# A change to a kernel

A Trainium2 kernel in Tile. Each change is traced through the code before it is run; then its result is given, and at the end why.

## The inputs

From the reference program:

~~~python
kernel_name = 'mk_decoder_preln_d1_seqx_r4_360aa9'
~~~

The reference program's inputs, by name, type and shape:

~~~text
x: float32 [8, 112, 512]
ctx_2048: float32 [8, 375, 512]
L0_attn_Wqkv_w: float32 [1536, 512]
L0_attn_Wqkv_b: float32 [1536]
L0_xattn_ln_w: float32 [512]
L0_xattn_ln_b: float32 [512]
L0_xattn_wq: float32 [2048, 512]
L0_xattn_wq_scale: float32 []
L0_xattn_q_in_scale: float32 [512]
L0_xattn_wqx: float32 [2048, 512]
L0_xattn_wqx_scale: float32 []
L0_xattn_qx_in_scale: float32 [512]
L0_xattn_wk: float32 [1024, 512]
L0_xattn_wk_scale: float32 []
L0_xattn_k_in_scale: float32 [512]
L0_xattn_wv: float32 [1024, 512]
L0_xattn_wv_scale: float32 []
L0_xattn_v_in_scale: float32 [512]
L0_xattn_w_kv_x: float32 [2048, 512]
L0_xattn_qln_w: float32 [128]
L0_xattn_qln_b: float32 [128]
L0_xattn_kln_w: float32 [128]
L0_xattn_kln_b: float32 [128]
L0_xattn_qxln_w: float32 [128]
L0_xattn_qxln_b: float32 [128]
L0_xattn_kxln_w: float32 [128]
L0_xattn_kxln_b: float32 [128]
L0_xattn_wproj: float32 [512, 4096]
L0_xattn_proj_w_scale: float32 []
L0_xattn_proj_in_scale: float32 []
L0_xattn_proj_smooth: float32 [4096]
L0_ffn_w_gate_up: float32 [4096, 512]
L0_ffn_w_proj: float32 [512, 2048]
~~~

## The kernel

This version passes the check below. Parts that the changes do not touch are left out, as marked.

~~~python
from contextlib import ExitStack
import ml_dtypes
import numpy as np
import concourse.bass as bass
import concourse.tile as tile
from concourse import mybir
# ... lines 7 to 12 stand in the diff
ALU = mybir.AluOpType
AX = mybir.AxisListType
P = 128
B, S, H = 8, 112, 512
HB = B // 2
SH = HB * S
KC = H // P
SC, NJ, CJ = 375, 3, 125
LN_EPS = 1e-5
# ... lines 22 to 27 stand in the diff
def decoder_layer(
    ctx: ExitStack,
    tc: tile.TileContext,
    x: bass.AP,
    ctxT: bass.AP,
    vecs: bass.AP,
    vbias: bass.AP,
    rope: bass.AP,
    wqkv: bass.AP,
    wattn: bass.AP,
    wgu: bass.AP,
    wdown: bass.AP,
    out: bass.AP,
):
# ... lines 42 to 62 stand in the diff
        xs.append(t)
    for b in range(HB):
        nc.sync.dma_start(out=xs[b], in_=x[b])
    vec = const.tile([P, NV], F32, tag="vec", name="vec")
    nc.sync.dma_start(out=vec, in_=vecs)
    w_qk = [load_w(wqkv[0]), load_w(wqkv[1])]
    tab = const.tile([P, 4, S], F32, tag="tab", name="tab")
    nc.sync.dma_start(out=tab, in_=rope)
    for b in range(HB, B):
        nc.sync.dma_start(out=xs[b], in_=x[b])
    w_v = load_w(wqkv[2])
    vb = const.tile([S, H], F32, tag="vb", name="vb")
    nc.sync.dma_start(out=vb, in_=vbias.partition_broadcast(S))
    ident = const.tile([P, P], F32, tag="ident", name="ident")
    make_identity(nc, ident)
    mask = const.tile([S, S], F32, tag="mask", name="mask")
    make_causal_mask(nc, mask, -10000.0)
    expo = const.tile([P, 16], F32, tag="expo", name="expo")
    nc.gpsimd.memset(expo, -0.5)
    ones1 = const.tile([P, 1], F32, tag="ones1", name="ones1")
# ... lines 83 to 107 stand in the diff
        mv = sm(2)
# ... lines 109 to 148 stand in the diff
        a2 = st.enter_context(tc.tile_pool(name="a2", bufs=2))
        hT = a1.tile([P, KC, B * S], F32, tag="hT", name="hT")
        for half in range(2):
            hs = []
            for i in range(HB):
# ... lines 154 to 167 stand in the diff
                )
            qb = a2.tile([P, HB, S], F32, tag="qb", name=uid("qb"))
            nc.scalar.activation(
                qb.rearrange("p b s -> p (b s)"), pq[:, :SH], AF.Identity, bias=col(V_QKB + oc)
            )
            sw = a2.tile([P, HB, S], F32, tag="sw", name=uid("sw"))
# ... lines 174 to 176 left out
            t = 2 * (oc // 4)
            c = tab[:, t : t + 1, :].to_broadcast([P, HB, S])
            s = tab[:, t + 1 : t + 2, :].to_broadcast([P, HB, S])
            d = a1.tile([P, HB, S], F32, tag=f"qk{half}_{oc}", name=f"qk{half}_{oc}")
            nc.gpsimd.tensor_tensor(qb, qb, c, ALU.mult)
            nc.vector.tensor_tensor(sw, sw, s, ALU.mult)
            nc.gpsimd.tensor_tensor(d, qb, sw, ALU.add)
            qk[half, oc] = d
        def scores(b):
            half, i = divmod(b, HB)
            pv = ps()
            for k in range(KC):
# ... lines 189 to 195 stand in the diff
            v = a2.tile([S, 16, 33], F32, tag="v", name=uid("v"))
            nc.gpsimd.memset(v[:, :, 32:33], 1.0)
            nc.vector.tensor_tensor(
                v[:, :, 0:32],
                pv[:S, :].rearrange("p (h d) -> p h d", d=32),
                vb.rearrange("p (h d) -> p h d", d=32),
                ALU.add,
            )
            banks = [ps() for _ in range(4)]
            for oc in range(4):
                for r in range(4):
                    rows = slice(32 * r, 32 * r + 32)
                    nc.tensor.matmul(
                        banks[r][:S, oc * S : (oc + 1) * S],
                        lhsT=qk[half, oc][rows, i, :],
                        rhs=qk[half, 4 + oc][rows, i, :],
# ... lines 212 to 215 left out
            for r in range(4):
                p = a2.tile([S, 4, S], F32, tag="p", name=uid("p"), bufs=6)
                nc.vector.tensor_tensor(
                    p,
                    banks[r][:S, :SH].rearrange("p (h t) -> p h t", t=S),
                    mask.rearrange("p (o t) -> p o t", o=1).to_broadcast([S, 4, S]),
                    ALU.add,
                )
                nm = sm(4)
                nc.vector.tensor_reduce(nm[:S], p, AX.X, ALU.max, negate=True)
                nc.gpsimd.tensor_tensor(
                    p, p, nm[:S].rearrange("p (h o) -> p h o", o=1).to_broadcast([S, 4, S]), ALU.add
                )
                nc.scalar.activation(p, p, AF.Exp)
                ps_.append(p)
            return v, ps_
        def turned(b, v, ps_):
            pts = []
            for r in range(4):
                tp = ps()
                for oc in range(4):
                    nc.tensor.transpose(
                        tp[:S, oc * S : (oc + 1) * S], ps_[r][:, oc, :], ident[:S, :S]
                    )
                pt = a2.tile([S, 4, S], F32, tag="pt", name=uid("pt"), bufs=4)
                src = tp[:S, :SH].rearrange("p (h t) -> p h t", t=S)
                if r % 2:
                    nc.vector.tensor_copy(pt, src)
                else:
                    nc.scalar.copy(pt, src)
                pts.append(pt)
            return v, pts
        def attended(b, v, pts):
            for g in range(2):
                po = ps()
                for j in range(8):
                    h = 8 * g + j
                    nc.tensor.matmul(
                        po[:S, 33 * j : 33 * j + 33],
# ... lines 255 to 259 left out
                po3 = po[:S, : 8 * 33].rearrange("p (h d) -> p h d", d=33)
                ri = sm(8)
                ri3 = ri[:S].rearrange("p (h o) -> p h o", o=1)
                nc.vector.reciprocal(ri3, po3[:, :, 32:33])
                o = a2.tile([S, 8, 32], F32, tag="o", name=uid("o"))
                nc.vector.tensor_tensor(
                    o, po3[:, :, 0:32], ri3.to_broadcast([S, 8, 32]), ALU.mult
                )
                xg = xs[b][:, g * 256 : (g + 1) * 256]
                nc.gpsimd.tensor_tensor(xg, xg, o.rearrange("p h d -> p (h d)"), ALU.add)
# ... lines 270 to 278 stand in the diff
                attended(b - 1, *pts)
# ... lines 280 to 321 stand in the diff
                nc.tensor.transpose(
# ... lines 323 to 421 stand in the diff
                        pp[:S, j * S : (j + 1) * S],
                        lhsT=qT[:, j * S : (j + 1) * S],
                        rhs=kT[:, (j // 2) * S : (j // 2 + 1) * S],
# ... lines 425 to 452 stand in the diff
                        po[:, g * 2 * S : (g + 1) * 2 * S],
                        lhsT=v[:, g * P : (g + 1) * P],
                        rhs=pT[:, g * 2 * S : (g + 1) * 2 * S],
                        start=True,
# ... lines 457 to 497 stand in the diff
                    for j in range(NJ):
                        nc.tensor.transpose(
                            tp[:, j * CJ : (j + 1) * CJ],
# ... lines 501 to 513 stand in the diff
                        pp[:S, :SC],
                        lhsT=qT[:, j * S : (j + 1) * S],
                        rhs=kT[:, j // 2, :],
# ... lines 517 to 535 stand in the diff
                    for h in range(4):
                        nc.tensor.transpose(
                            tp[:CJ, h * S : (h + 1) * S],
                            p[:, h, j * CJ : (j + 1) * CJ],
                            ident[:S, :S],
# ... lines 541 to 547 stand in the diff
                        nc.tensor.matmul(
                            po[:, g * 2 * S : (g + 1) * 2 * S],
                            lhsT=vx[:, j, g * P : (g + 1) * P],
                            rhs=pT[:, j, g * 2 * S : (g + 1) * 2 * S],
                            start=(j == 0),
# ... lines 553 to 620 stand in the diff
        for blk in range(2):
            for half in range(2):
                cols = slice(half * SH, (half + 1) * SH)
                pair = []
# ... lines 625 to 643 stand in the diff
                    s2_ = f2.tile([P, SH], F32, tag="s2", name=uid("s2"))
                    nc.scalar.activation(s2_, d, AF.Square)
                    nc.gpsimd.tensor_tensor(sq[:, cols], sq[:, cols], s2_, ALU.add)
        if u % 2:
            if u + 1 < NU:
                wg = weights("gu", u + 1)
            last = u == NU - 1
            if last:
                pr = ps()
                for b in range(B):
# ... lines 654 to 656 left out
                        rhs=ones1,
                        start=True,
                        stop=True,
                    )
                rstd = rsqrt(pr[:S, 0:B], B, S, RMS_EPS, 1.0 / FF)
# ... lines 662 to 674 stand in the diff
                    nc.vector.tensor_tensor(ys[b], ys[b], po[:S, :], ALU.add)
                if last:
                    nc.vector.scalar_tensor_tensor(
                        ys[b], ys[b], rstd[:S, b : b + 1], xs[b], ALU.mult, ALU.add
                    )
                    nc.sync.dma_start(out=out[b], in_=ys[b])
def kernel(**inputs):
    import concourse.bacc as bacc
    from concourse.bass_utils import run_bass_kernel_spmd
    a = {k: np.asarray(v) for k, v in inputs.items()}
    def X(name):
# ... lines 686 to 688 left out
    def by_input(w):
        return w.reshape(-1, 512, KC, P).transpose(0, 3, 2, 1)
# ... lines 691 to 695 left out
    vecs = np.concatenate(
        [columns(qkvb[:1024]), columns(X("ln_w")), columns(X("ln_b"))]
        + [columns(X(n + "_in_scale")) for n in ("q", "k", "v", "qx")]
        + [columns(X(n)) for n in ("qln_w", "qln_b", "kln_w", "kln_b")]
        + [columns(X(n)) for n in ("qxln_w", "qxln_b", "kxln_w", "kxln_b")]
        + [columns(X("proj_smooth"))]
        + [
            np.broadcast_to(X(n).reshape(1, 1), (P, 1))
# ... lines 704 to 708 left out
    kv = by_input(beside(X("wk"), X("wv")))
    kvx = by_input(beside(X("w_kv_x")[:1024], X("w_kv_x")[1024:]))
    wattn = np.concatenate(
        [np.stack([wq, kv, wp[:4]], 1), np.stack([wqx, kvx, wp[4:]], 1)], 0
    )
    gu = a["L0_ffn_w_gate_up"]
# ... lines 715 to 743 left out
~~~

## The check

Each version is built for the chip and then run in the instruction-level simulator with its race detector on. The run must end, and the outputs must be finite and agree with the reference within bounds. A version can fail by a data race, a semaphore race, a deadlock, NaN or inf, wrong values, a read of memory that it has not written, or a refusal by the build. The simulator fills memory that was never written with NaN and refuses most reads of bytes that still belong to an earlier tile. Tile gives a tile its slot at its first write; tiles of one tag take their slots in the order in which the code first writes them, while other ready work may be reordered; a deadlock over slots is found when the kernel is built.

## Change 1, to the kernel above

~~~diff
--- before.py
+++ after.py
@@ -7,6 +7,7 @@
 from concourse._compat import with_exitstack
 from concourse.masks import make_causal_mask, make_identity
 F32 = mybir.dt.float32
+F32R = mybir.dt.float32r
 BF = mybir.dt.bfloat16
 U16 = mybir.dt.uint16
 AF = mybir.ActivationFunctionType
@@ -22,6 +23,7 @@
 RMS_EPS = float(2.0**-23)
 FF = 2048
 CLIP = float(np.float32(ml_dtypes.bfloat16(1e-8)))
+ISD = float(P) ** -0.5
 V_QKB, V_LNW, V_LNB, V_INS, V_HLN, V_SM, V_SC = 0, 8, 12, 16, 32, 40, 72
 NV = 78
 @with_exitstack
@@ -42,21 +44,29 @@
     nc = tc.nc
     const = ctx.enter_context(tc.tile_pool(name="const", bufs=1))
     xpool = ctx.enter_context(tc.tile_pool(name="x", bufs=1))
-    wpool = ctx.enter_context(tc.tile_pool(name="w", bufs=6))
+    wpool = ctx.enter_context(tc.tile_pool(name="w", bufs=12))
     small = ctx.enter_context(tc.tile_pool(name="small", bufs=6))
-    psum = ctx.enter_context(tc.tile_pool(name="psum", bufs=8, space=bass.MemoryType.PSUM))
+    banks8 = ctx.enter_context(ExitStack())
+    psum = banks8.enter_context(tc.tile_pool(name="psum", bufs=8, space=bass.MemoryType.PSUM))
+    attention = ctx.enter_context(ExitStack())
+    hlpool = attention.enter_context(tc.tile_pool(name="hl", bufs=32))
     count = [0]
     def uid(s):
         count[0] += 1
         return f"{s}_{count[0]}"
-    def ps():
-        return psum.tile([P, 512], F32, tag="ps", name=uid("ps"))
+    def ps(tag="ps", bufs=None):
+        return psum.tile([P, 512], F32, tag=tag, name=uid(tag), bufs=bufs)
+    def pa():
+        return ps("pa", 4)
     def sm(n, dt=F32):
         return small.tile([P, n], dt, tag=f"sm{n}", name=uid("sm"))
-    def load_w(src):
-        w = wpool.tile([P, KC, 512], F32, tag="w", name=uid("w"))
-        nc.sync.dma_start(out=w, in_=src)
-        return w
+    def load_w(src, pool=None, tag="w", bufs=None):
+        ws = []
+        for k in range(KC):
+            w = (pool or wpool).tile([P, 512], F32, tag=tag, name=uid(tag), bufs=bufs)
+            nc.sync.dma_start(out=w, in_=src[:, k, :])
+            ws.append(w)
+        return ws
     xs = []
     for b in range(B):
         t = xpool.tile([S, H], F32, tag=f"x{b}", name=f"x{b}")
@@ -83,25 +93,44 @@
     nc.gpsimd.memset(ones1, 1.0)
     gones = const.tile([P, P], BF, tag="gones", name="gones")
     nc.gpsimd.memset(gones, 0.0)
-    nc.gpsimd.memset(gones[0:64, 0:64], 1.0)
-    nc.gpsimd.memset(gones[64:128, 64:128], 1.0)
+    nc.gpsimd.memset(gones[0:64, 0:64], 1.0 / 128.0)
+    nc.gpsimd.memset(gones[64:128, 64:128], 1.0 / 128.0)
     rins = const.tile([P, 16], F32, tag="rins", name="rins")
     nc.vector.reciprocal(rins, vec[:, V_INS : V_INS + 16])
     rsm = const.tile([P, 32], F32, tag="rsm", name="rsm")
     nc.vector.reciprocal(rsm, vec[:, V_SM : V_SM + 32])
+    nc.vector.tensor_scalar_mul(rsm[:, 0:16], rsm[:, 0:16], vec[:, V_SC + 2 : V_SC + 3])
     psc = const.tile([P, 1], F32, tag="psc", name="psc")
     nc.vector.tensor_mul(psc, vec[:, V_SC + 5 : V_SC + 6], vec[:, V_SC + 4 : V_SC + 5])
+    epsc = const.tile([P, 4], F32, tag="epsc", name="epsc")
+    nc.vector.tensor_mul(epsc, vec[:, V_SC : V_SC + 4], vec[:, V_SC : V_SC + 4])
+    nc.vector.reciprocal(epsc, epsc)
+    nc.vector.tensor_scalar_mul(epsc, epsc, LN_EPS)
+    sgn = const.tile([P, 4], F32, tag="sgn", name="sgn")
+    nc.vector.tensor_scalar(sgn, vec[:, V_SC : V_SC + 4], 0.0, 2.0, ALU.is_ge, ALU.mult)
+    nc.vector.tensor_scalar_add(sgn, sgn, -1.0)
+    hln = const.tile([P, 8], F32, tag="hln", name="hln")
+    for i, (sg, f) in enumerate(((0, ISD), (None, ISD), (1, 1.0), (None, 1.0), (3, ISD), (None, ISD), (None, 1.0), (None, 1.0))):
+        v = vec[:, V_HLN + i : V_HLN + i + 1]
+        if sg is None:
+            nc.vector.tensor_scalar_mul(hln[:, i : i + 1], v, f)
+        else:
+            nc.vector.tensor_scalar(hln[:, i : i + 1], v, sgn[:, sg : sg + 1], f, ALU.mult, ALU.mult)
     def col(i):
         return vec[:, i : i + 1]
+    def hcol(i):
+        return hln[:, i : i + 1]
+    def power(ve, n, rows):
+        r = sm(n)
+        nc.gpsimd.tensor_tensor(r[:rows], ve[:rows], expo[:rows, :n], ALU.pow)
+        return r
     def rsqrt(var, n, rows, eps, scale=None):
         ve = sm(n)
         if scale is None:
             nc.vector.tensor_scalar_add(ve[:rows], var, eps)
         else:
             nc.vector.tensor_scalar(ve[:rows], var, scale, eps, ALU.mult, ALU.add)
-        r = sm(n)
-        nc.gpsimd.tensor_tensor(r[:rows], ve[:rows], expo[:rows, :n], ALU.pow)
-        return r
+        return power(ve, n, rows)
     def layernorm(dst, src):
         st = sm(6)
         nc.vector.bn_stats(st[:S], src)
@@ -109,40 +138,66 @@
         nc.vector.bn_aggr(mv[:S], st[:S])
         r = rsqrt(mv[:S, 1:2], 1, S, LN_EPS)
         nc.vector.tensor_scalar(dst, src, mv[:S, 0:1], r[:S], ALU.subtract, ALU.mult)
-    def head_norms(parts):
+    def head_stats(parts, groups):
         rows, n = parts[0].shape[0], len(parts)
         mv = small.tile([P, n, 2], F32, tag=f"mv{n}", name=uid("mv"))
         for i, a in enumerate(parts):
             st = sm(6)
             nc.vector.bn_stats(st[:rows], a)
             nc.vector.bn_aggr(mv[:rows, i, :], st[:rows])
-        r = rsqrt(mv[:rows, :, 1], n, rows, LN_EPS)
-        for i, a in enumerate(parts):
-            nc.vector.tensor_scalar(
-                a, a, mv[:rows, i, 0:1], r[:rows, i : i + 1], ALU.subtract, ALU.mult
-            )
-    def fp8_round(pool, y, dst, n, last):
-        y16 = pool.tile([P, n], BF, tag="f8y", name=uid("y16"))
-        nc.vector.tensor_scalar(y16, y, 448.0, -448.0, ALU.min, ALU.max)
-        pw = pool.tile([P, n], U16, tag="f8p", name=uid("pw"))
-        nc.vector.tensor_single_scalar(pw, y16.bitcast(U16), 0x7F80, ALU.bitwise_and)
+        ve = sm(n)
+        at = 0
+        for m, eps in groups:
+            eps = eps if isinstance(eps, float) else eps[:rows]
+            nc.vector.tensor_scalar_add(ve[:rows, at : at + m], mv[:rows, at : at + m, 1], eps)
+            at += m
+        r = power(ve, n, rows)
+        nm = sm(n)
+        nc.vector.scalar_tensor_tensor(nm[:rows], mv[:rows, :, 0], -1.0, r[:rows], ALU.mult, ALU.mult)
+        return r, nm
+    def normalise(dst, src, r, nm, i):
+        rows = src.shape[0]
+        nc.scalar.activation(
+            dst, src, AF.Identity, bias=nm[:rows, i : i + 1], scale=r[:rows, i : i + 1]
+        )
+    def fp8_round(pool, y16, dst, n, last):
         big = pool.tile([P, n], BF, tag="f8m", name=uid("big"))
-        nc.vector.tensor_scalar(big, pw.bitcast(BF), 2.0**-6, 1.5 * 2.0**20, ALU.max, ALU.mult)
+        nc.scalar.activation(big, y16, AF.Abs, scale=2.0**20)
+        nc.vector.tensor_scalar(y16, y16, 448.0, -448.0, ALU.min, ALU.max)
+        nc.vector.tensor_scalar(big, big, 448.0 * 2.0**20, 1.5 * 2.0**14, ALU.min, ALU.max)
         t = pool.tile([P, n], F32, tag="f8t", name=uid("f8t"))
         nc.gpsimd.tensor_tensor(t, y16, big, ALU.add)
         last.tensor_tensor(dst, t, big, ALU.subtract)
-    def transposed_half(src, half, dst, w=None, b=None):
+    def transposed_half(src, half, sink):
         for k in range(KC):
             tp = ps()
             for i in range(HB):
                 nc.tensor.transpose(
                     tp[:, i * S : (i + 1) * S], src[i][:, k * P : (k + 1) * P], ident[:S, :S]
                 )
-            d = dst[:, k, half * SH : (half + 1) * SH]
-            if w is None:
-                nc.scalar.copy(d, tp[:, :SH])
+            sink(k, tp[:, :SH])
+    raws, split = {}, {}
+    def load_step(s, what):
+        raws[s, what] = load_w(wattn[s, what])
+    def split_chunk(s, what, k):
+        w = raws[s, what][k]
+        hi = hlpool.tile([P, 512], F32R, tag="hl", name=uid("hi"))
+        lo = hlpool.tile([P, 512], F32R, tag="hl", name=uid("lo"))
+        if what == 2:
+            nc.scalar.copy(hi, w)
+            nc.gpsimd.tensor_tensor(lo, w, hi.bitcast(F32), ALU.subtract)
+        else:
+            if what == 0:
+                cuts = [(slice(0, 512), 0 if s < 4 else 3)]
             else:
-                nc.vector.tensor_scalar(d, tp[:, :SH], col(w + k), col(b + k), ALU.mult, ALU.add)
+                cuts = [(slice(0, 256), 1), (slice(256, 512), 2)]
+            for cut, m in cuts:
+                c = col(V_INS + 4 * m + k)
+                nc.scalar.activation(hi[:, cut], w[:, cut], AF.Copy, scale=c)
+                nc.vector.scalar_tensor_tensor(
+                    lo[:, cut], w[:, cut], c, hi[:, cut].bitcast(F32), ALU.mult, ALU.subtract
+                )
+        split.setdefault((s, what), []).append((hi, lo))
     HALVES = [(h % 32 + 16) % 32 for h in range(32)]
     with ExitStack() as st:
         a1 = st.enter_context(tc.tile_pool(name="a1", bufs=1))
@@ -154,14 +209,15 @@
                 h = a2.tile([S, H], F32, tag="h", name=uid("h"), bufs=4)
                 layernorm(h, xs[half * HB + i])
                 hs.append(h)
-            transposed_half(hs, half, hT)
+            cols = slice(half * SH, (half + 1) * SH)
+            transposed_half(hs, half, lambda k, tp: nc.scalar.copy(hT[:, k, cols], tp))
         qk = {}
         def project_qk(half, oc):
             pq = ps()
             for k in range(KC):
                 nc.tensor.matmul(
                     pq[:, :SH],
-                    lhsT=w_qk[oc // 4][:, k, (oc % 4) * P : (oc % 4 + 1) * P],
+                    lhsT=w_qk[oc // 4][k][:, (oc % 4) * P : (oc % 4 + 1) * P],
                     rhs=hT[:, k, half * SH : (half + 1) * SH],
                     start=(k == 0),
                     stop=(k == KC - 1),
@@ -189,7 +245,7 @@
                 nc.tensor.matmul(
                     pv[:S, :],
                     lhsT=hT[:, k, b * S : (b + 1) * S],
-                    rhs=w_v[:, k, :],
+                    rhs=w_v[k],
                     start=(k == 0),
                     stop=(k == KC - 1),
                 )
@@ -270,9 +326,15 @@
         for half in range(2):
             for oc in (0, 4, 1, 5, 2, 6, 3, 7):
                 project_qk(half, oc)
-        w_next = [load_w(wattn[0, j]) for j in range(3)]
+        load_step(0, 0)
+        load_step(0, 1)
         wait = None
         for b in range(B + 1):
+            if 3 <= b < 7:
+                split_chunk(0, 0, b - 3)
+                split_chunk(0, 1, b - 3)
+            elif b == 7:
+                load_step(0, 2)
             pts = turned(b - 1, *wait) if wait else None
             wait = scores(b) if b < B else None
             if pts:
@@ -280,42 +342,36 @@
     with ExitStack() as outer:
         q1 = outer.enter_context(tc.tile_pool(name="q1", bufs=1))
         w2 = outer.enter_context(tc.tile_pool(name="w2", bufs=2))
-        xqx = q1.tile([P, KC, B * S], F32, tag="xqx", name="xqx")
-        def project_out(b, w, cq):
+        xqx16 = q1.tile([P, KC, B * S], BF, tag="xqx16", name="xqx16")
+        def both(out_, lhsT, parts, cut, first, last):
+            for i, part in enumerate(parts):
+                nc.tensor.matmul(
+                    out_, lhsT=lhsT, rhs=part[:, cut], start=first and i == 0, stop=last and i == 1
+                )
+        def project_out(s, b, cq):
             po = ps()
             for j in range(4):
-                nc.tensor.matmul(
-                    po[:S, :],
-                    lhsT=cq[:, j * S : (j + 1) * S],
-                    rhs=w[2][:, j, :],
-                    start=(j == 0),
-                    stop=(j == 3),
-                )
+                both(po[:S, :], cq[:, j * S : (j + 1) * S], split[s, 2][j], slice(0, 512), j == 0, j == 3)
             nc.vector.scalar_tensor_tensor(xs[b], po[:S, :], psc[:S], xs[b], ALU.mult, ALU.add)
         def quantised(po, head):
-            y = w2.tile([P, 4, S], F32, tag="f8x", name=uid("y"))
+            y = w2.tile([P, 4, S], BF, tag="f8y", name=uid("y"))
             nc.vector.tensor_tensor(
                 y,
                 po[:, :SH].rearrange("p (h s) -> p h s", s=S),
                 rsm[:, head : head + 4].rearrange("p (h o) -> p h o", o=1).to_broadcast([P, 4, S]),
                 ALU.mult,
             )
-            cq = w2.tile([P, SH], F32, tag="cq", name=uid("cq"))
+            cq = w2.tile([P, SH], F32R, tag="cq", name=uid("cq"))
             fp8_round(w2, y.rearrange("p h s -> p (h s)"), cq, SH, nc.gpsimd)
             return cq
-        def project_q(b, w, xq, scale, pool):
-            pq = ps()
+        def project_q(s, b, xq):
+            pq = pa()
             for k in range(KC):
-                nc.tensor.matmul(
-                    pq[:S, :],
-                    lhsT=xq[:, k, b * S : (b + 1) * S],
-                    rhs=w[0][:, k, :],
-                    start=(k == 0),
-                    stop=(k == KC - 1),
-                )
-            q = pool.tile([S, 512], F32, tag="q", name=uid("q"))
-            nc.scalar.activation(q, pq[:S, :], AF.Identity, scale=vec[:S, scale : scale + 1])
-            return q
+                both(
+                    pq[:S, :], xq[:, k, b * S : (b + 1) * S], split[s, 0][k], slice(0, 512),
+                    k == 0, k == KC - 1,
+                )
+            return pq
         def turn_q(q, ln, pool):
             tp = ps()
             for j in range(4):
@@ -323,99 +379,104 @@
                     tp[:, j * S : (j + 1) * S], q[:, j * P : (j + 1) * P], ident[:S, :S]
                 )
             qT = pool.tile([P, SH], F32, tag="qT", name=uid("qT"))
-            nc.scalar.activation(qT, tp[:, :SH], AF.Identity, bias=col(ln + 1), scale=col(ln))
+            nc.scalar.activation(qT, tp[:, :SH], AF.Identity, bias=hcol(ln + 1), scale=hcol(ln))
             return qT
-        def run(first, stages, extra=None):
-            nonlocal w_next
-            project, turn, score, turn_p, attend = stages
-            items = [(c, b) for c in range(4) for b in range(B)]
+        def run(first, stages, extra, early):
+            project, normed, turn, score, weigh, turn_p, attend = stages
+            items = [(first + c, b) for c in range(4) for b in range(B)]
             n = len(items)
-            ws, st1, st2, st3 = {}, {}, {}, {}
+            at = {}
             for i in range(n + 3):
+                if i < n:
+                    s, b = items[i]
+                    extra(s, b)
+                    at[i] = project(s, b)
+                if 0 <= i - 3 < n:
+                    project_out(*items[i - 3], at.pop(i - 3))
+                if 0 <= i - 2 < n:
+                    t2 = turn_p(at[i - 2])
                 if 0 <= i - 1 < n:
-                    t1 = turn(*st1.pop(i - 1))
-                if i < n:
-                    c, b = items[i]
-                    if b == 0:
-                        ws[c] = w_next
-                    if b == 3 and first + c < 7:
-                        w_next = [load_w(wattn[first + c + 1, j]) for j in range(3)]
-                    st1[i] = project(b, ws[c])
-                    if extra:
-                        extra(c, b)
+                    t = turn(at[i - 1])
+                if i < n and early:
+                    at[i] = normed(at[i])
                 if 0 <= i - 2 < n:
-                    t2 = turn_p(*st2.pop(i - 2))
-                if 0 <= i - 3 < n:
-                    c, b = items[i - 3]
-                    project_out(b, ws[c], st3.pop(i - 3))
+                    at[i - 2] = quantised(attend(t2), 4 * items[i - 2][0])
                 if 0 <= i - 1 < n:
-                    st2[i - 1] = score(*t1)
-                if 0 <= i - 2 < n:
-                    po = attend(*t2)
-                    st3[i - 2] = quantised(po, 4 * (first + items[i - 2][0]))
-        def quantise(lnT, m, k, half, dst):
-            y = w2.tile([P, SH], F32, tag="f8x", name=uid("y"))
-            src = lnT[:, k, half * SH : (half + 1) * SH]
-            nc.vector.tensor_scalar_mul(y, src, rins[:, 4 * m + k : 4 * m + k + 1])
-            r = w2.tile([P, SH], F32, tag="f8r", name=uid("f8r"))
-            fp8_round(w2, y, r, SH, nc.vector)
-            nc.scalar.activation(
-                dst[:, k, half * SH : (half + 1) * SH], r, AF.Copy, scale=col(V_INS + 4 * m + k)
-            )
+                    at[i - 1] = weigh(score(t))
+                if i < n and not early:
+                    at[i] = normed(at[i])
         with ExitStack() as st:
             s1 = st.enter_context(tc.tile_pool(name="s1", bufs=1))
+            xq = [s1.tile([P, KC, B * S], F32R, tag=f"xq{m}", name=f"xq{m}") for m in range(3)]
+            with ExitStack() as st0:
+                s0 = st0.enter_context(tc.tile_pool(name="s0", bufs=2))
+                for half in range(2):
+                    hs = []
+                    for i in range(HB):
+                        h = s0.tile([S, H], F32, tag="h", name=uid("h"), bufs=4)
+                        layernorm(h, xs[half * HB + i])
+                        layernorm(h, h)
+                        hs.append(h)
+                    cols = slice(half * SH, (half + 1) * SH)
+                    def quantise(k, tp):
+                        ln = s0.tile([P, SH], F32, tag="ln", name=uid("ln"))
+                        nc.vector.tensor_scalar(
+                            ln, tp, col(V_LNW + k), col(V_LNB + k), ALU.mult, ALU.add
+                        )
+                        for m in range(4):
+                            y = s0.tile([P, SH], BF, tag="y", name=uid("y"), bufs=4)
+                            nc.scalar.activation(
+                                y, ln, AF.Copy, scale=rins[:, 4 * m + k : 4 * m + k + 1]
+                            )
+                            dst = (xq[m] if m < 3 else xqx16)[:, k, cols]
+                            fp8_round(s0, y, dst, SH, nc.vector)
+                    transposed_half(hs, half, quantise)
             s2 = st.enter_context(tc.tile_pool(name="s2", bufs=2))
-            lnT = s1.tile([P, KC, B * S], F32, tag="lnT", name="lnT")
-            xq = [s1.tile([P, KC, B * S], F32, tag=f"xq{m}", name=f"xq{m}") for m in range(3)]
-            for half in range(2):
-                hs = []
-                for i in range(HB):
-                    h = s2.tile([S, H], F32, tag="h", name=uid("h"), bufs=4)
-                    layernorm(h, xs[half * HB + i])
-                    layernorm(h, h)
-                    hs.append(h)
-                transposed_half(hs, half, lnT, V_LNW, V_LNB)
-                for m in range(3):
-                    for k in range(KC):
-                        quantise(lnT, m, k, half, xq[m])
-            def project(b, w):
-                q = project_q(b, w, xq[0], V_SC, s2)
-                pkv = ps()
+            banks8.close()
+            psum = outer.enter_context(tc.tile_pool(name="psum4", bufs=4, space=bass.MemoryType.PSUM))
+            def project(s, b):
+                pq = project_q(s, b, xq[0])
+                pkv = pa()
                 for m in range(2):
                     for k in range(KC):
-                        nc.tensor.matmul(
+                        both(
                             pkv[:S, m * 256 : (m + 1) * 256],
-                            lhsT=xq[1 + m][:, k, b * S : (b + 1) * S],
-                            rhs=w[1][:, k, m * 256 : (m + 1) * 256],
-                            start=(k == 0),
-                            stop=(k == KC - 1),
+                            xq[1 + m][:, k, b * S : (b + 1) * S],
+                            split[s, 1][k],
+                            slice(m * 256, (m + 1) * 256),
+                            k == 0,
+                            k == KC - 1,
                         )
+                r, nm = head_stats(
+                    [pq[:S, j * P : (j + 1) * P] for j in range(4)]
+                    + [pkv[:S, j * P : (j + 1) * P] for j in range(2)],
+                    [(4, epsc[:, 0:1]), (2, epsc[:, 1:2])],
+                )
+                return pq, pkv, r, nm
+            def normed(a):
+                pq, pkv, r, nm = a
+                q = s2.tile([S, 512], F32, tag="q", name=uid("q"))
                 kk = s2.tile([S, 256], F32, tag="k", name=uid("k"))
-                nc.scalar.activation(
-                    kk, pkv[:S, 0:256], AF.Identity, scale=vec[:S, V_SC + 1 : V_SC + 2]
-                )
                 v = s2.tile([S, 256], F32, tag="v", name=uid("v"), bufs=3)
-                nc.scalar.activation(
-                    v, pkv[:S, 256:512], AF.Identity, scale=vec[:S, V_SC + 2 : V_SC + 3]
-                )
-                head_norms(
-                    [q[:, j * P : (j + 1) * P] for j in range(4)]
-                    + [kk[:, j * P : (j + 1) * P] for j in range(2)]
-                )
+                for j in range(4):
+                    normalise(q[:, j * P : (j + 1) * P], pq[:S, j * P : (j + 1) * P], r, nm, j)
+                for j in range(2):
+                    normalise(kk[:, j * P : (j + 1) * P], pkv[:S, j * P : (j + 1) * P], r, nm, 4 + j)
+                nc.scalar.copy(v, pkv[:S, 256:512])
                 return q, kk, v
-            def turn(q, kk, v):
-                qT = turn_q(q, V_HLN, s2)
+            def turn(a):
+                q, kk, v = a
+                qT = turn_q(q, 0, s2)
                 tp = ps()
                 for j in range(2):
                     nc.tensor.transpose(
                         tp[:, j * S : (j + 1) * S], kk[:, j * P : (j + 1) * P], ident[:S, :S]
                     )
                 kT = s2.tile([P, 2 * S], F32, tag="kT", name=uid("kT"))
-                nc.vector.tensor_scalar(
-                    kT, tp[:, : 2 * S], col(V_HLN + 2), col(V_HLN + 3), ALU.mult, ALU.add
-                )
+                nc.vector.tensor_scalar(kT, tp[:, : 2 * S], hcol(2), hcol(3), ALU.mult, ALU.add)
                 return qT, kT, v
-            def score(qT, kT, v):
+            def score(a):
+                qT, kT, v = a
                 pp = ps()
                 for j in range(4):
                     nc.tensor.matmul(
@@ -425,28 +486,35 @@
                         start=True,
                         stop=True,
                     )
-                pp3 = pp[:S, :SH].rearrange("p (h t) -> p h t", t=S)
-                mx = sm(4)
-                nc.vector.tensor_reduce(mx[:S], pp3, AX.X, ALU.max)
+                nm = sm(4)
+                nc.vector.tensor_reduce(
+                    nm[:S], pp[:S, :SH].rearrange("p (h t) -> p h t", t=S), AX.X, ALU.max, negate=True
+                )
                 p = s2.tile([S, 4, S], F32, tag="p", name=uid("p"))
-                bc = mx[:S].rearrange("p (h o) -> p h o", o=1).to_broadcast([S, 4, S])
-                nc.vector.tensor_tensor(p, pp3, bc, ALU.subtract)
-                nc.scalar.activation(p, p, AF.Exp, scale=float(P) ** -0.5)
                 sums = sm(4)
-                nc.vector.tensor_reduce(sums[:S], p, AX.X, ALU.add)
+                for j in range(4):
+                    nc.scalar.activation(
+                        p[:, j, :], pp[:S, j * S : (j + 1) * S], AF.Exp,
+                        bias=nm[:S, j : j + 1], accum_out=sums[:S, j : j + 1],
+                    )
+                return p, sums, v
+            def weigh(a):
+                p, sums, v = a
                 ri = sm(4)
                 nc.vector.reciprocal(ri[:S], sums[:S])
-                bc = ri[:S].rearrange("p (h o) -> p h o", o=1).to_broadcast([S, 4, S])
+                bc = ri[:S].rearrange("p (h o) -> p h o", o=1).to_broadcast([S, 4, p.shape[2]])
                 nc.gpsimd.tensor_tensor(p, p, bc, ALU.mult)
                 return p, v
-            def turn_p(p, v):
+            def turn_p(a):
+                p, v = a
                 tp = ps()
                 for j in range(4):
                     nc.tensor.transpose(tp[:S, j * S : (j + 1) * S], p[:, j, :], ident[:S, :S])
                 pT = s2.tile([S, SH], F32, tag="pT", name=uid("pT"))
                 nc.scalar.copy(pT, tp[:S, :SH])
                 return pT, v
-            def attend(pT, v):
+            def attend(a):
+                pT, v = a
                 po = ps()
                 for g in range(2):
                     nc.tensor.matmul(
@@ -457,41 +525,74 @@
                         stop=True,
                     )
                 return po
-            def quantise_qx(c, b):
-                if c == 2:
-                    quantise(lnT, 3, b % KC, b // KC, xqx)
-            run(0, (project, turn, score, turn_p, attend), quantise_qx)
+            def extra(s, b):
+                if b == 0:
+                    if s:
+                        for k in range(KC):
+                            split_chunk(s, 1, k)
+                elif b <= 2:
+                    if b == 1:
+                        load_step(s + 1, 0)
+                        if s < 3:
+                            load_step(s + 1, 1)
+                    for k in range(2 * b - 2, 2 * b):
+                        split_chunk(s, 2, k)
+                elif b == 3:
+                    load_step(s + 1, 2)
+                else:
+                    split_chunk(s + 1, 0, b - 4)
+            run(0, (project, normed, turn, score, weigh, turn_p, attend), extra, False)
         with ExitStack() as st:
             s1 = st.enter_context(tc.tile_pool(name="c1", bufs=1))
             s2 = st.enter_context(tc.tile_pool(name="c2", bufs=2))
-            ct = []
+            cts, wx = {}, {}
+            def load_ct(i):
+                t = s1.tile([P, KC, SC], F32, tag="ct", name=uid("ct"), bufs=2)
+                nc.sync.dma_start(out=t, in_=ctxT[i % B])
+                cts[i] = t
+            wx[4] = load_w(wattn[4, 1], s1, "wx", 8)
+            load_ct(0)
+            xqx = s1.tile([P, KC, B * S], F32R, tag="xqx", name="xqx")
             for b in range(B):
-                t = s1.tile([P, KC, SC], F32, tag=f"ct{b}", name=f"ct{b}")
-                nc.sync.dma_start(out=t, in_=ctxT[b])
-                ct.append(t)
-            def project(b, w):
-                q = project_q(b, w, xqx, V_SC + 3, s2)
-                kx = s2.tile([CJ, NJ, 256], F32, tag="k", name=uid("k"))
-                vx = s2.tile([CJ, NJ, 256], F32, tag="v", name=uid("v"), bufs=3)
+                cols = slice(b * S, (b + 1) * S)
+                nc.vector.tensor_copy(xqx[:, :, cols], xqx16[:, :, cols])
+            def project(s, b):
+                pq = project_q(s, b, xqx)
+                ct = cts.pop((s - 4) * B + b)
+                pkvs = []
                 for j in range(NJ):
-                    pkv = ps()
+                    pkv = pa()
                     for k in range(KC):
                         nc.tensor.matmul(
                             pkv[:CJ, :],
-                            lhsT=ct[b][:, k, j * CJ : (j + 1) * CJ],
-                            rhs=w[1][:, k, :],
+                            lhsT=ct[:, k, j * CJ : (j + 1) * CJ],
+                            rhs=wx[s][k],
                             start=(k == 0),
                             stop=(k == KC - 1),
                         )
-                    nc.scalar.copy(kx[:, j, :], pkv[:CJ, 0:256])
-                    nc.scalar.copy(vx[:, j, :], pkv[:CJ, 256:512])
-                head_norms([q[:, j * P : (j + 1) * P] for j in range(4)])
-                head_norms(
-                    [kx[:, j, g * P : (g + 1) * P] for j in range(NJ) for g in range(2)]
-                )
+                    pkvs.append(pkv)
+                q = head_stats([pq[:S, j * P : (j + 1) * P] for j in range(4)], [(4, epsc[:, 3:4])])
+                kv = head_stats(
+                    [pkvs[j][:CJ, g * P : (g + 1) * P] for j in range(NJ) for g in range(2)],
+                    [(6, LN_EPS)],
+                )
+                return pq, pkvs, q, kv
+            def normed(a):
+                pq, pkvs, qn, kn = a
+                q = s2.tile([S, 512], F32, tag="q", name=uid("q"))
+                kx = s2.tile([CJ, NJ, 256], F32, tag="k", name=uid("k"), bufs=1)
+                vx = s2.tile([CJ, NJ, 256], F32, tag="v", name=uid("v"), bufs=3)
+                for j in range(4):
+                    normalise(q[:, j * P : (j + 1) * P], pq[:S, j * P : (j + 1) * P], *qn, j)
+                for j in range(NJ):
+                    for g in range(2):
+                        cut = slice(g * P, (g + 1) * P)
+                        normalise(kx[:, j, cut], pkvs[j][:CJ, cut], *kn, 2 * j + g)
+                    nc.scalar.copy(vx[:, j, :], pkvs[j][:CJ, 256:512])
                 return q, kx, vx
-            def turn(q, kx, vx):
-                qT = turn_q(q, V_HLN + 4, s2)
+            def turn(a):
+                q, kx, vx = a
+                qT = turn_q(q, 4, s2)
                 kT = s2.tile([P, 2, SC], F32, tag="kT", name=uid("kT"))
                 for g in range(2):
                     tp = ps()
@@ -501,13 +602,12 @@
                             kx[:, j, g * P : (g + 1) * P],
                             ident[:CJ, :CJ],
                         )
-                    nc.vector.tensor_scalar(
-                        kT[:, g, :], tp[:, :SC], col(V_HLN + 6), col(V_HLN + 7), ALU.mult, ALU.add
-                    )
+                    nc.vector.tensor_scalar(kT[:, g, :], tp[:, :SC], hcol(6), hcol(7), ALU.mult, ALU.add)
                 return qT, kT, vx
-            def score(qT, kT, vx):
-                sc = float(P) ** -0.5
-                p = s2.tile([S, 4, SC], F32, tag="p", name=uid("p"))
+            def score(a):
+                qT, kT, vx = a
+                p = s2.tile([S, 4, SC], F32, tag="p", name=uid("p"), bufs=1)
+                sums = sm(4)
                 for j in range(4):
                     pp = ps()
                     nc.tensor.matmul(
@@ -517,19 +617,14 @@
                         start=True,
                         stop=True,
                     )
-                    mx = sm(1)
-                    nc.vector.tensor_reduce(mx[:S], pp[:S, :SC], AX.X, ALU.max)
                     nm = sm(1)
-                    nc.vector.tensor_scalar_mul(nm[:S], mx[:S], -sc)
-                    sums = sm(1)
+                    nc.vector.tensor_reduce(nm[:S], pp[:S, :SC], AX.X, ALU.max, negate=True)
                     nc.scalar.activation(
-                        p[:, j, :], pp[:S, :SC], AF.Exp, bias=nm[:S], scale=sc, accum_out=sums[:S]
-                    )
-                    ri = sm(1)
-                    nc.vector.reciprocal(ri[:S], sums[:S])
-                    nc.vector.tensor_scalar_mul(p[:, j, :], p[:, j, :], ri[:S])
-                return p, vx
-            def turn_p(p, vx):
+                        p[:, j, :], pp[:S, :SC], AF.Exp, bias=nm[:S], accum_out=sums[:S, j : j + 1]
+                    )
+                return p, sums, vx
+            def turn_p(a):
+                p, vx = a
                 pT = s2.tile([CJ, NJ, SH], F32, tag="pT", name=uid("pT"), bufs=1)
                 for j in range(NJ):
                     tp = ps()
@@ -541,7 +636,8 @@
                         )
                     nc.scalar.copy(pT[:, j, :], tp[:CJ, :SH])
                 return pT, vx
-            def attend(pT, vx):
+            def attend(a):
+                pT, vx = a
                 po = ps()
                 for g in range(2):
                     for j in range(NJ):
@@ -553,68 +649,90 @@
                             stop=(j == NJ - 1),
                         )
                 return po
-            run(4, (project, turn, score, turn_p, attend))
+            def extra(s, b):
+                i = (s - 4) * B + b + 1
+                if i < 4 * B:
+                    load_ct(i)
+                if b <= 2 and b:
+                    for k in range(2 * b - 2, 2 * b):
+                        split_chunk(s, 2, k)
+                if s == 7:
+                    return
+                if b == 1:
+                    load_step(s + 1, 0)
+                elif b == 3:
+                    load_step(s + 1, 2)
+                elif b >= 4:
+                    split_chunk(s + 1, 0, b - 4)
+                    if b == 4:
+                        wx[s + 1] = load_w(wattn[s + 1, 1], s1, "wx", 8)
+            run(4, (project, normed, turn, score, weigh, turn_p, attend), extra, True)
+    attention.close()
+    psum = ctx.enter_context(tc.tile_pool(name="psum8", bufs=8, space=bass.MemoryType.PSUM))
     f1 = ctx.enter_context(tc.tile_pool(name="f1", bufs=1))
     f2 = ctx.enter_context(tc.tile_pool(name="f2", bufs=2))
     NU = FF // 256
-    def ternary(raw, dst):
-        for k in range(4):
-            w = f2.tile([P, 512], BF, tag="tw", name=uid("tw"))
-            nc.scalar.copy(w, raw[:, k, :])
-            aw = f2.tile([P, 512], BF, tag="ta", name=uid("ta"))
-            nc.vector.tensor_single_scalar(
-                aw.bitcast(U16), w.bitcast(U16), 0x7FFF, ALU.bitwise_and
-            )
-            pg = ps()
-            nc.tensor.matmul(pg, lhsT=gones, rhs=aw, start=True, stop=True)
-            g = f2.tile([P, 512], BF, tag="tg", name=uid("tg"))
-            nc.vector.tensor_scalar(g, pg, 1.0 / 64.0, CLIP, ALU.mult, ALU.max)
-            on = f2.tile([P, 512], BF, tag="to", name=uid("to"))
-            nc.vector.scalar_tensor_tensor(on, g, 257.0 / 512.0, aw, ALU.mult, ALU.is_lt)
-            wh = f2.tile([P, 512], BF, tag="th", name=uid("th"))
-            nc.vector.tensor_tensor(wh, on, g, ALU.mult)
-            nc.vector.scalar_tensor_tensor(
-                wh.bitcast(U16), w.bitcast(U16), 0x8000, wh.bitcast(U16),
-                ALU.bitwise_and, ALU.bitwise_or,
-            )
-            nc.vector.tensor_tensor(wh, wh, w, ALU.subtract)
-            nc.vector.tensor_tensor(wh, wh, w, ALU.add)
-            nc.scalar.copy(dst[:, k, :], wh)
-    raws = {}
+    def ternary(w, dst):
+        wh = f2.tile([P, 512], BF, tag="tw", name=uid("tw"))
+        nc.scalar.activation(wh, w, AF.Copy, scale=0.5)
+        aw = f2.tile([P, 512], BF, tag="ta", name=uid("ta"))
+        nc.scalar.activation(aw, w, AF.Abs)
+        pg = ps()
+        nc.tensor.matmul(pg, lhsT=gones, rhs=aw, start=True, stop=True)
+        g = f2.tile([P, 512], BF, tag="tg", name=uid("tg"))
+        nc.vector.tensor_scalar_max(g, pg, CLIP / 2.0)
+        th = f2.tile([P, 512], BF, tag="th", name=uid("th"))
+        nc.vector.tensor_tensor(th, g, aw, ALU.is_lt)
+        nc.vector.tensor_tensor(th, th, g, ALU.mult)
+        nc.vector.scalar_tensor_tensor(
+            th.bitcast(U16), wh.bitcast(U16), 0x8000, th.bitcast(U16),
+            ALU.bitwise_and, ALU.bitwise_or,
+        )
+        nc.gpsimd.tensor_tensor(th, th, wh, ALU.subtract)
+        nc.gpsimd.tensor_tensor(th, th, wh, ALU.add)
+        nc.scalar.activation(dst, th, AF.Copy, scale=2.0)
     order = []
     for u in range(NU):
         order.append(("gu", u))
         if u % 2:
             order.append(("down", u // 2))
     loaded = [0]
+    fraws = {}
     def load_next():
         if loaded[0] < len(order):
             what, i = order[loaded[0]]
             loaded[0] += 1
-            raws[what, i] = load_w(wgu[i] if what == "gu" else wdown[i])
+            fraws[what, i] = load_w(wgu[i] if what == "gu" else wdown[i])
     for _ in range(3):
         load_next()
     def weights(what, i):
-        d = f2.tile([P, 4, 512], F32, tag=f"wf_{what}", name=uid("wf"), bufs=2 if what == "gu" else 1)
-        ternary(raws.pop((what, i)), d)
+        d = f2.tile([P, 4, 512], F32R, tag=f"wf_{what}", name=uid("wf"))
+        for k, w in enumerate(fraws.pop((what, i))):
+            ternary(w, d[:, k, :])
         load_next()
         return d
+    def parted(pool, tag, src, dst):
+        nc.scalar.copy(dst[0], src)
+        nc.vector.tensor_tensor(dst[1], src, dst[0].bitcast(F32), ALU.subtract)
     wg = weights("gu", 0)
-    hT = f1.tile([P, KC, B * S], F32, tag="h3T", name="h3T")
+    hT = [f1.tile([P, KC, B * S], F32R, tag=f"h3T{m}", name=f"h3T{m}") for m in range(2)]
     for half in range(2):
         hs = []
         for i in range(HB):
             h = f2.tile([S, H], F32, tag="h", name=uid("h"), bufs=4)
             layernorm(h, xs[half * HB + i])
             hs.append(h)
-        transposed_half(hs, half, hT)
+        cols = slice(half * SH, (half + 1) * SH)
+        transposed_half(
+            hs, half, lambda k, tp: parted(f2, "h", tp, [hT[0][:, k, cols], hT[1][:, k, cols]])
+        )
     sq = f1.tile([P, B * S], F32, tag="sq", name="sq")
     ys = [f1.tile([S, H], F32, tag=f"y{b}", name=f"y{b}") for b in range(B)]
     hid = None
     for u in range(NU):
         wcur = wg
         if u % 2 == 0:
-            hid = f2.tile([P, 4, B * S], F32, tag="hid", name=uid("hid"))
+            hid = [f2.tile([P, 4, B * S], F32R, tag=f"hid{m}", name=uid("hid")) for m in range(2)]
             wg = weights("gu", u + 1)
         else:
             wd = weights("down", u // 2)
@@ -625,19 +743,19 @@
                 for m in range(2):
                     pp = ps()
                     for k in range(KC):
-                        nc.tensor.matmul(
-                            pp[:, :SH],
-                            lhsT=wcur[:, k, m * 256 + blk * P : m * 256 + (blk + 1) * P],
-                            rhs=hT[:, k, cols],
-                            start=(k == 0),
-                            stop=(k == KC - 1),
-                        )
+                        for part in range(2):
+                            nc.tensor.matmul(
+                                pp[:, :SH],
+                                lhsT=wcur[:, k, m * 256 + blk * P : m * 256 + (blk + 1) * P],
+                                rhs=hT[part][:, k, cols],
+                                start=(k == 0 and part == 0),
+                                stop=(k == KC - 1 and part == 1),
+                            )
                     pair.append(pp)
-                sg = f2.tile([P, SH], F32, tag="sg", name=uid("sg"))
-                nc.scalar.activation(sg, pair[0][:, :SH], AF.Sigmoid)
-                nc.vector.tensor_tensor(sg, sg, pair[0][:, :SH], ALU.mult)
-                d = hid[:, 2 * (u % 2) + blk, cols]
-                nc.vector.tensor_tensor(d, sg, pair[1][:, :SH], ALU.mult)
+                d = f2.tile([P, SH], F32, tag="sg", name=uid("sg"))
+                nc.scalar.activation(d, pair[0][:, :SH], AF.Silu)
+                nc.vector.tensor_tensor(d, d, pair[1][:, :SH], ALU.mult)
+                parted(f2, "hid", d, [t[:, 2 * (u % 2) + blk, cols] for t in hid])
                 if u == 0 and blk == 0:
                     nc.scalar.activation(sq[:, cols], d, AF.Square)
                 else:
@@ -662,13 +780,14 @@
             for b in range(B):
                 po = ps()
                 for k in range(4):
-                    nc.tensor.matmul(
-                        po[:S, :],
-                        lhsT=hid[:, k, b * S : (b + 1) * S],
-                        rhs=wd[:, k, :],
-                        start=(k == 0),
-                        stop=(k == 3),
-                    )
+                    for part in range(2):
+                        nc.tensor.matmul(
+                            po[:S, :],
+                            lhsT=hid[part][:, k, b * S : (b + 1) * S],
+                            rhs=wd[:, k, :],
+                            start=(k == 0 and part == 0),
+                            stop=(k == 3 and part == 1),
+                        )
                 if u == 1:
                     nc.vector.tensor_copy(ys[b], po[:S, :])
                 else:
~~~

### Trace

1. Inventory, in diff order.
 - Head: F32R and ISD are added.
 - Pools: `w` becomes 12 slots of [P,512]. `psum` sits in its own stack `banks8`. `hl` has 32 slots. `pa` is a second PSUM tag.
 - Constants: gones is 1/128, rsm is partly scaled, and epsc, sgn and hln are new.
 - Helpers: head_stats, normalise, a shorter fp8_round, the sink form of transposed_half, load_step and split_chunk.
 - Self-attention start: weights by chunk, and splits at b=3..6.
 - Run loop: reordered, with project, normed and weigh as separate stages.
 - Self stages: pool s0, `psum4`, F32R products.
 - Cross stages: `ct` with 2 slots, `wx` with 8, `k` and `p` with 1.
 - FFN: `psum8`, a new ternary, hi/lo pairs for h3T and hid, Silu.

2. PSUM banks. `banks8.close()` comes before `psum4`, which holds `ps` with 4 slots and `pa` with 4 slots, 8 banks in all. `ps()` closes over the name `psum` of the same function, so the rebinding reaches it. `psum4` lies on `outer` and ends before `psum8` opens. Nothing exceeds eight banks.

3. Do the `pa` slots starve? A self item takes two (pq, pkv) and a cross item takes four. `normed` empties them in the same trip, before the next `project`. It needs only q, k and v slots. With `early`, turn(i-1) precedes normed(i), so the single cross `k` slot has had its last read in `turn`. The `v` tag with 3 slots holds items i, i-1 and i-2; item i-3 was attended in the trip before. The single `p` slot is read by turn_p before the next score writes. The single `pT` slot is read by attend in its own trip. No wait points at a later instruction.

4. The `w` ring. w_qk takes 8 tiles and w_v takes 4, together 12. Steps (0,0) and (0,1) follow after project_qk, when the 8 w_qk slots can be released. At b=7, (0,2) finds slots of chunks split at b=3..6; should it take w_v's instead, scores(7) frees them and does not need (0,2). At (0,1), (1,0) and (1,1) need 8 slots beside (0,2)'s 4, which is 12. At b=3, (1,2) comes after (0,2) was split at b=1,2. At s=3 the loads are (4,0) and (4,2). In the cross phase `wx` has its own tag; wx[6] at s=5, b=4 comes after project(4,7).

5. The `hl` ring. By trip 0: 16 tiles. Then (0,2) makes 24 and (1,0) at b=4..7 makes 32. extra(1,0) writes 8 for (1,1): (0,0) and (0,1) had their last reads in project(0,7), one item earlier. (1,2) takes the other 8. (2,0) at s=1, b=4 needs the slots of (0,2), last read by project_out(0,7) at i=10, which is s=1, b=2. The last step 7 returns after its own (7,2) split, so `load_step(8,...)` never occurs. Every `split[s, 2][j]` exists by i=2 of its step, before project_out at i=3.

6. Small tiles. head_stats with n=6 shares tag sm6 with the bn_stats tiles. Only r and nm stay live to `normed`; 4 of 6 slots remain. In cross, q's r and nm are sm4, and no sm4 tile is written between project and the early normed. Closed.

7. SBUF, cross phase, in bytes with 32-byte rounding.
 - Const: vec 320, tab 1792, vb 2048, ident 512, mask 448, expo 64, ones1 32, gones 256, rins 64, rsm 128, psc, epsc, sgn and hln 32 each, which is 5792.
 - x 16384, w 24576, hl 65536. Small has seven tags, six at 32 and mv6 at 64, times 6, which is 1536. Base: 113824.
 - xqx16 7168. w2: f8y 1792, f8m 1792, f8t 3584, cq 3584, which is 10752.
 - c1: ct 12032, wx 16384, xqx 14336, which is 42752.
 - c2: q 4096, k 3072, v 9216, qT 3584, kT 6016, p 6016, pT 5376, which is 37376.
 - Total 211872 against 208 KiB = 212992, the usable size the Trainium skill's SBUF page gives approximately. It fits by about 1,000 bytes.

8. SBUF, FFN phase. After `attention.close()` the base is 48288. f1: 28672 + 3584 + 16384 = 48640. f2: ternary tags 8192, wf_gu and wf_down 32768, h 8192, hid 57344, sg and s2 7168, which is 113664. Total 210592, again under. The first phase (a1 and a2, 82560) and the self phase (82688) stay near 197000.

9. fp8_round: does big with a full mantissa still round to 3 bits? Take y=±m·2^e and big=m·2^(20+e). The ulp is 2^(e-3), and big is an even multiple of it, so ties stay even. For m=1 and negative y the sum falls one binade lower, where -2^e is exact anyway. For m=2-2^-7, big is 8192·2^e short of the next binade, so y cannot cross it. The floor 1.5·2^14 has ulp 2^-9, the subnormal step. Clipping at 448 gives step 32. Same result as before.

10. ternary: the old test was g·257/512 < aw, the new one is g/2 < aw. The next bf16 value above g/2 has ratio 1+2^-7/m with m<2, above 1+2^-8, so the decisions agree. The halving of w and the final scale 2.0 are exact.

11. Norm algebra. LN(sc·x) equals sign(sc)·(x-mean)/sqrt(var+eps/sc²); epsc and sgn give that. hln carries ISD on q's weight and bias, so Exp needs no scale. The v scale is in rsm[:,0:16], heads of steps 0..3. Weights carry in_scale per input row, with m=0,1,2 and m=3 for s>=4, while xq stays unscaled. Consistent.

12. Operands. Each F32R tile is written as F32R by a compute engine, and both matmul sides are F32R; ct and wx stay F32 together. Vector instructions take one PSUM tensor (`d` and pair[1], tp and dst[0]). GpSimd touches only SBUF. `accum_out` goes to separate columns of sums, as the former version also left its sums unseeded. In pkv, group m=0 ends before m=1 starts in the same bank.

13. First reads. xqx16 is written for all k and both halves in the s0 block before the copy to xqx. `sq` and `ys` keep their first writes at u=0 and u=1. FFN load order gu0, gu1, down0, gu2 matches the calls to `weights`.

14. Weighing. No fault was found. The riskiest points are the cross margin of about 1,000 bytes and the hl ring; the latter is closed by `project_out(*items[i - 3], at.pop(i - 3))` falling before b=4. A pass is the forecast, with a residual chance of a build refusal over space or an F32R rule the printed lines do not show.

Verdict before the run: it passes the check (chance of passing: 80 in 100).

### Result

The version passed the check. It also gave the right result on a Trainium2 chip.

## Why change 1 passed

A near version deadlocked:

~~~text
DeadlockException: Deadlock detected!
Tile wx_1702_6027 (needed by I-6028, InstDMACopy from kernel.py::67) is waiting for a slot of tag 'wx' of pool 'c1' (bufs=1); all of that tag's slots are held by wx_1701_6025.
Tile ct_1733_6132 (needed by I-6133, InstDMACopy from kernel.py::553) is waiting for a slot of tag 'ct' of pool 'c1' (bufs=3); all of that tag's slots are held by ct_1705_6033, ct_1706_6035, ct_1707_6046.
Tile pa_1743_6159 (needed by I-6160, InstMatmult from kernel.py::569) is waiting for a slot of tag 'pa' of pool 'psum4' (bufs=4); all of that tag's slots are held by pa_1709_6057, pa_1710_6062, pa_1711_6067, pa_1742_6150.
[cut]
~~~

From that version to this one (the hunks that bear on the fault; 4 others are left out):

~~~diff
--- before.py
+++ after.py
@@ -61,8 +61,8 @@
     def sm(n, dt=F32):
         return small.tile([P, n], dt, tag=f"sm{n}", name=uid("sm"))
-    def load_w(src, pool=None, tag="w"):
+    def load_w(src, pool=None, tag="w", bufs=None):
         ws = []
         for k in range(KC):
-            w = (pool or wpool).tile([P, 512], F32, tag=tag, name=uid(tag))
+            w = (pool or wpool).tile([P, 512], F32, tag=tag, name=uid(tag), bufs=bufs)
             nc.sync.dma_start(out=w, in_=src[:, k, :])
             ws.append(w)
@@ -550,10 +548,9 @@
             cts, wx = {}, {}
             def load_ct(i):
-                t = s1.tile([P, KC, SC], F32, tag="ct", name=uid("ct"), bufs=3)
+                t = s1.tile([P, KC, SC], F32, tag="ct", name=uid("ct"), bufs=2)
                 nc.sync.dma_start(out=t, in_=ctxT[i % B])
                 cts[i] = t
-            wx[4] = load_w(wattn[4, 1], s1, "wx")
-            for i in range(2):
-                load_ct(i)
+            wx[4] = load_w(wattn[4, 1], s1, "wx", 8)
+            load_ct(0)
             xqx = s1.tile([P, KC, B * S], F32R, tag="xqx", name="xqx")
             for b in range(B):
@@ -669,5 +666,5 @@
                     split_chunk(s + 1, 0, b - 4)
                     if b == 4:
-                        wx[s + 1] = load_w(wattn[s + 1, 1], s1, "wx")
+                        wx[s + 1] = load_w(wattn[s + 1, 1], s1, "wx", 8)
             run(4, (project, normed, turn, score, weigh, turn_p, attend), extra, True)
     attention.close()
~~~

The near version broke at the cross weights. `load_w` creates four [P, 512] tiles per call, and `project` reads all four `wx[s][k]` for each of the three values of j. `wx[4]` is read again by project(4,1) to project(4,7), and the three key/value products of project(4,0) need all four chunks before they can give back their `pa` slots, so all four must be resident together.

`wx[4] = load_w(wattn[4, 1], s1, "wx", 8)` gives room for two steps. `wx[5]`, loaded at s=4, b=4, takes the other four slots. `wx[6]`, loaded at s=5, b=4, reuses those of `wx[4]`, last read in project(4,7).

The near version called `load_w` without `bufs`, so tag `wx` took the one slot of pool `c1`. The message names that pair: `wx_1702_6027` waits for the slot held by `wx_1701_6025`. The holder cannot be released before matmuls that need the waiter. The rule comes from the code's read order and the message's slot count. The waiting `pa` tile is part of the circle: by the count of names, `pa_1743_6159` is the first key/value product of project(4,1), which reads the held chunk, and three of the four `pa` slots are held by the unfinished products of project(4,0), which need the waiting chunk. The waiting `ct` tile is a likely consequence, since `project` stops.

Eight slots cost 16384 bytes per partition. The cross phase then totals 211872 of about 212992, so the space also had to be found.

The trace in hindsight. The forecast was right. Step 4 came nearest to the deciding point: `wx` has its own tag, and "wx[6] at s=5, b=4 comes after project(4,7)". With step 1's eight slots this closes reuse. It did not say that the four chunks of one load must be held together, which is where the near version stopped, and it did not trace the two `ct` slots trip by trip. Step 7's total recounts to 211872, leaving about 1,000 bytes; step 8's recounts to 210592. The `hl` ring of step 5 also holds: project_out(0,7) runs at i=10, before the b=4 reuse at i=12. The pass settles step 14's open doubts about a space refusal and an F32R rule; the chip run was right too.

To carry over. When one weight tile is split into chunks under one tag, count how many chunks are live before the first chunk's last read, and check the tag's `bufs`, the pool's default included, against that number plus any prefetched step.
